# Moving the TensorE filler matmuls from the fast path to just before the branch on the window check

A Trainium2 kernel in raw Bass, reviewed for correctness before it was run.

## The reference

~~~python
import numpy as np
import jax
import jax.numpy as jnp
def _softmax(x, axis=-1):
    return jax.nn.softmax(x, axis=axis)
def _gelu(x):
    return jax.nn.gelu(x, approximate=True)
def _silu(x):
    return jax.nn.silu(x)
def _sigmoid(x):
    return jax.nn.sigmoid(x)
def _layernorm(x, axis=-1, eps=1e-05):
    m = jnp.mean(x, axis=axis, keepdims=True)
    v = jnp.var(x, axis=axis, keepdims=True)
    return (x - m) / jnp.sqrt(v + eps)
def _scatter_add(tgt, idx, src, axis=0):
    return tgt.at[idx].add(src)
def _segment_sum(src, seg, n):
    return jax.ops.segment_sum(src, seg, n)
kernel_name = 'mk_gnn_preln_d1_gnn_r8_cd0185'
def setup_inputs(seed: int=0):
    np.random.seed(seed)
    _w = jnp.asarray
    def _rec_inputs():
        import jax
        import jax.numpy as jnp
        _gk = jax.random.key(seed)
        x = -0.0003713 + 1 * jax.random.normal(jax.random.fold_in(_gk, 1), (12500, 128), jnp.float32)
        src = jax.random.randint(jax.random.fold_in(_gk, 2), (200000,), 0, 12500, jnp.int32)
        dst = jax.random.randint(jax.random.fold_in(_gk, 3), (200000,), 0, 12500, jnp.int32)
        _o = jnp.argsort(dst, stable=True)
        src = src[_o]
        dst = dst[_o]
        edge_attr_128 = 5.93493e-05 + 1.00006 * jax.random.normal(jax.random.fold_in(_gk, 11), (200000, 128), jnp.float32)
        return (x, src, dst, edge_attr_128)
    x, src, dst, edge_attr_128 = _rec_inputs()
    def _L0_gnn_setup():
        import jax, jax.numpy as jnp
        import numpy as np
        N_NODES = 12500
        N_EDGES = 75000
        D_NODE = 128
        D_EDGE = 128
        HIDDEN = 128
        LN_EPS = 1e-05
        key = jax.random.key(seed)
        ks = jax.random.split(key, 12)
        x = jax.random.normal(ks[0], (N_NODES, D_NODE), dtype=jnp.float32)
        edge_index = jax.random.randint(ks[1], (2, N_EDGES), 0, N_NODES, dtype=jnp.int64)
        edge_attr = jax.random.normal(ks[2], (N_EDGES, D_EDGE), dtype=jnp.float32)
        in_dim = D_NODE + D_EDGE
        s1 = 1.0 / np.sqrt(in_dim)
        s2 = 1.0 / np.sqrt(HIDDEN)
        W1 = jax.random.uniform(ks[3], (in_dim, HIDDEN), minval=-s1, maxval=s1, dtype=jnp.float32)
        b1 = jax.random.uniform(ks[4], (HIDDEN,), minval=-s1, maxval=s1, dtype=jnp.float32)
        W2 = jax.random.uniform(ks[5], (HIDDEN, HIDDEN), minval=-s2, maxval=s2, dtype=jnp.float32)
        b2 = jax.random.uniform(ks[6], (HIDDEN,), minval=-s2, maxval=s2, dtype=jnp.float32)
        W3 = jax.random.uniform(ks[7], (HIDDEN, D_NODE), minval=-s2, maxval=s2, dtype=jnp.float32)
        b3 = jax.random.uniform(ks[8], (D_NODE,), minval=-s2, maxval=s2, dtype=jnp.float32)
        ln_w = jnp.ones((D_NODE,), dtype=jnp.float32)
        ln_b = jnp.zeros((D_NODE,), dtype=jnp.float32)
        return {'x': x, 'edge_index': edge_index, 'edge_attr': edge_attr, 'W1': W1, 'b1': b1, 'W2': W2, 'b2': b2, 'W3': W3, 'b3': b3, 'ln_w': ln_w, 'ln_b': ln_b}
    _L0_gnn_all = _L0_gnn_setup()
    _L0_gnn_in = {k: v for k, v in _L0_gnn_all.items() if k in ('W1', 'b1', 'W2', 'b2', 'W3', 'b3', 'ln_w', 'ln_b')}
    del _L0_gnn_all
    return {'x': x, 'src': src, 'dst': dst, 'edge_attr_128': edge_attr_128, 'L0_gnn_W1': _L0_gnn_in['W1'], 'L0_gnn_b1': _L0_gnn_in['b1'], 'L0_gnn_W2': _L0_gnn_in['W2'], 'L0_gnn_b2': _L0_gnn_in['b2'], 'L0_gnn_W3': _L0_gnn_in['W3'], 'L0_gnn_b3': _L0_gnn_in['b3'], 'L0_gnn_ln_w': _L0_gnn_in['ln_w'], 'L0_gnn_ln_b': _L0_gnn_in['ln_b']}
def reference(x, src, dst, edge_attr_128, L0_gnn_W1, L0_gnn_b1, L0_gnn_W2, L0_gnn_b2, L0_gnn_W3, L0_gnn_b3, L0_gnn_ln_w, L0_gnn_ln_b):
    import jax
    import jax.numpy as jnp
    def _L0_gnn_ref(x, edge_index, edge_attr, W1, b1, W2, b2, W3, b3, ln_w, ln_b):
        import jax, jax.numpy as jnp
        import numpy as np
        N_NODES = 12500
        N_EDGES = 75000
        D_NODE = 128
        D_EDGE = 128
        HIDDEN = 128
        LN_EPS = 1e-05
        col = edge_index[1]
        agg = jax.ops.segment_sum(edge_attr, col, num_segments=x.shape[0])
        h = jnp.concatenate([x, agg], axis=-1)
        h = jax.nn.relu(h @ W1 + b1)
        h = jax.nn.relu(h @ W2 + b2)
        h = h @ W3 + b3
        mu = jnp.mean(h, axis=-1, keepdims=True)
        var = jnp.mean(jnp.square(h - mu), axis=-1, keepdims=True)
        h = (h - mu) * jax.lax.rsqrt(var + LN_EPS) * ln_w + ln_b
        return h
    edge_index = jnp.stack([src, dst])
    h = jnp.maximum(_layernorm(x, axis=-1), 0.0)
    x = x + _L0_gnn_ref(h, edge_index, edge_attr_128, L0_gnn_W1, L0_gnn_b1, L0_gnn_W2, L0_gnn_b2, L0_gnn_W3, L0_gnn_b3, L0_gnn_ln_w, L0_gnn_ln_b)
    return x
_drawn_inputs = setup_inputs
def setup_inputs(seed=0):
    import zlib
    import numpy as np
    out = dict(_drawn_inputs(seed))
    spreads = {'L0_gnn_ln_w': (1.0, 0.2), 'L0_gnn_ln_b': (0.0, 0.1)}
    factors = {'L0_gnn_b1': 3.368}
    for name, (base, spread) in spreads.items():
        noise = np.random.default_rng([zlib.crc32(name.encode()), seed]).standard_normal(out[name].shape)
        drawn = base * np.exp(spread * noise) if base else spread * noise
        out[name] = jnp.asarray(drawn.astype(out[name].dtype))
    for name, factor in factors.items():
        out[name] = (out[name] * factor).astype(out[name].dtype)
    return out
~~~

## The kernel before

This version passed the check below.

Parts that the change does not touch are left out, as marked.

~~~python
from contextlib import ExitStack
import numpy as np
import concourse.bass as bass
from concourse import mybir
F32 = mybir.dt.float32
I32 = mybir.dt.int32
ALU = mybir.AluOpType
ACT = mybir.ActivationFunctionType
AX = mybir.AxisListType
P = 128
NODES, EDGES, D = 12500, 200000, 128
EPS = 1e-5
PER = 3
CHUNK = P * PER
WIN = 32
QC = P // WIN
HALF = QC // 2
LANDED = 2 * 16
QUAD = QC * CHUNK
QUADS = EDGES // QUAD
CHUNKS = QUADS * QC
TAIL0 = EDGES - CHUNK
DONE = CHUNKS * CHUNK - TAIL0
OCT = 2 * QC
GROUPS = NODES // CHUNK
LAST = GROUPS
LAST0 = GROUPS * CHUNK
LAST_PER = 2
LAST_N = NODES - LAST0
LAST_P = LAST_N // LAST_PER
LAST_CUT = LAST_P // 16 * 16
LAST_PARTS = ((0, LAST_CUT), (LAST_CUT, LAST_P))
ROWT = -(-(CHUNKS + 1) // P)
LROW = CHUNKS - (ROWT - 1) * P
NCOL = ROWT * P
RING = 8
SLACK = 96
NODES_PER_CHUNK = 24
BANK = 512
WINDOWS = -(-NODES // BANK)
AGG = WINDOWS * BANK
BLOCK = 12
BLOCKS = EDGES // (P * BLOCK)
REST = EDGES - BLOCKS * P * BLOCK
RP = 64
RC = REST // RP
TRIPLES = BLOCKS * BLOCK // 3 + 2
XAHEAD = 3
AHEAD = 6
UNDERWAY = 3
OUT_PARTS = ((0, 48), (48, 96), (96, P))
STEPS = GROUPS - 1
ROUNDS = (STEPS - 3) // 2
LEVEL_FROM = 2
STORED_EARLY = 8
WTS = 6 * 16
def gnn_kernel(nc, x, dst, edges, w1, b1, w2, b2, w3, b3, lnw, lnb, out):
    assert GROUPS == 32 and QUADS == 4 * STEPS + AHEAD and LAST_P * LAST_PER == LAST_N and RC * RP == REST
    with ExitStack() as ctx:
        def sb(name, shape, dt=F32):
            return ctx.enter_context(nc.sbuf_tensor(name, shape, dt))
        def sem(name):
            return ctx.enter_context(nc.semaphore(name))
        ring = sb("ring", [P, RING, QC * PER * D])
        agg = sb("agg", [P, AGG])
        xs = sb("xs", [P, GROUPS * CHUNK + LAST_PER * D])
        dst_i = sb("dst_i", [P, ROWT, CHUNK], I32)
        local = sb("local", [P, ROWT * CHUNK])
        local3 = local[:, :].rearrange("p (t k) -> p t k", t=ROWT)
        local_t = sb("local_t", [P, PER, NCOL])
        onehot = sb("onehot", [P, 2, OCT, PER, WIN])
        part = sb("part", [P, 2, D])
        place = sb("place", [P, 2, P])
        iota = sb("iota", [P, BANK])
        ident = sb("ident", [P, P])
        pidx = sb("pidx", [P, 1])
        widx = sb("widx", [P, 1])
        least = sb("least", [P, ROWT])
        turn = sb("turn", [P, ROWT])
        span = sb("span", [P, ROWT])
        least_row = sb("least_row", [1, NCOL])
        base_i = sb("base_i", [1, 3 + QUADS + 1 + 2], I32)
        row_at = sb("row_at", [P, QUADS + 1])
        rows_at = sb("rows_at", [P, AHEAD])
        excess = sb("excess", [P, 5])
        excess1 = sb("excess1", [P, 1])
        worst = sb("worst", [1, 1])
        flag_i = sb("flag_i", [1, 1], I32)
        signs = sb("signs", [1, 2, P])
        eps = sb("eps", [P, 1])
        root = sb("root", [P, 1])
        w1x = sb("w1x", [P, P])
        w1a = sb("w1a", [P, P])
        w2s = sb("w2s", [P, P])
        w3s = sb("w3s", [P, P])
        b1s = sb("b1s", [P, 1])
        b2s = sb("b2s", [P, 1])
        vec_row = sb("vec_row", [1, 3, D])
        vecs = sb("vecs", [P, 3, D])
        b3s, lnws, lnbs = (vecs[:, k, :] for k in range(3))
        x_stats = sb("x_stats", [P, PER, 6])
        x_mv = sb("x_mv", [P, PER, 2])
        x_std = sb("x_std", [P, PER])
        x_rstd = sb("x_rstd", [P, PER])
        x_shift = sb("x_shift", [P, PER])
        h = sb("h", [P, PER, D])
        h_t = sb("h_t", [P, CHUNK])
        h_last_t = sb("h_last_t", [P, LAST_N])
        hid1 = sb("hid1", [P, CHUNK])
        hid2 = sb("hid2", [P, PER, P])
        y = sb("y", [P, PER, D])
        z = sb("z", [P, PER, D])
        y_stats = sb("y_stats", [P, PER, 6])
        y_mv = sb("y_mv", [P, PER, 2])
        y_std = sb("y_std", [P, PER])
        y_rstd = sb("y_rstd", [P, PER])
        y_last_rstd = sb("y_last_rstd", [P, LAST_PER])
        def bank(name):
            return ctx.enter_context(nc.psum_tensor(name, [P, BANK], F32))
        part_ps = [bank("part_ps0"), bank("part_ps1")]
        place_ps = [bank("place_ps0"), bank("place_ps1")]
        ht_ps, hid1_ps, hid2_ps, y_ps = bank("ht_ps"), bank("hid1_ps"), bank("hid2_ps"), bank("y_ps")
        y_last_ps = part_ps[1]
        dst_padded = sem("dst_padded")
        dst_loaded = sem("dst_loaded")
        x_loaded = [sem("x_loaded_even"), sem("x_loaded_odd")]
        last_x_loaded = sem("last_x_loaded")
        wts_loaded = sem("wts_loaded")
        vec_loaded = sem("vec_loaded")
        vec_spread = sem("vec_spread")
        vecs_ready = sem("vecs_ready")
        iotas_ready = sem("iotas_ready")
        widx_ready = sem("widx_ready")
        eps_ready = sem("eps_ready")
        ident_ready = sem("ident_ready")
        agg_zeroed = sem("agg_zeroed")
        least_ready = sem("least_ready")
        local_ready = sem("local_ready")
        span_ready = sem("span_ready")
        least_t_done = sem("least_t_done")
        least_row_ready = sem("least_row_ready")
        local_t_done = sem("local_t_done")
        local_t_ready = sem("local_t_ready")
        tail_masked = sem("tail_masked")
        base_ready = sem("base_ready")
        row_at_done = sem("row_at_done")
        row_at_ready = sem("row_at_ready")
        excess_ready = sem("excess_ready")
        excess_t_done = sem("excess_t_done")
        worst_ready = sem("worst_ready")
        flag_ready = sem("flag_ready")
        edges_loaded = [sem(f"edges_loaded{k}") for k in range(RING)]
        onehot_ready = sem("onehot_ready")
        seg_done = sem("seg_done")
        part_copied = sem("part_copied")
        rows_ready = sem("rows_ready")
        place_ready = sem("place_ready")
        placed = sem("placed")
        added = sem("added")
        sp_went_on = sem("sp_went_on")
        dve_went_on = sem("dve_went_on")
        pool_went_on = sem("pool_went_on")
        dst2_loaded = sem("dst2_loaded")
        dst2_ready = sem("dst2_ready")
        block_loaded = [sem("block_loaded0"), sem("block_loaded1")]
        rest_loaded = sem("rest_loaded")
        block_done = sem("block_done")
        dense_ready = sem("dense_ready")
        dense_used = sem("dense_used")
        zeros_ready = sem("zeros_ready")
        window_done = sem("window_done")
        window_free = sem("window_free")
        x_stats_done = sem("x_stats_done")
        x_mv_ready = sem("x_mv_ready")
        x_std_ready = sem("x_std_ready")
        x_rstd_done = sem("x_rstd_done")
        x_shift_ready = sem("x_shift_ready")
        h_ready = sem("h_ready")
        h_transposed = sem("h_transposed")
        ht_ready = sem("ht_ready")
        x_biased = sem("x_biased")
        hid1_done = sem("hid1_done")
        hid1_ready = sem("hid1_ready")
        hid2_done = sem("hid2_done")
        hid2_ready = sem("hid2_ready")
        y_done = sem("y_done")
        y_evacuated = sem("y_evacuated")
        y_stats_done = sem("y_stats_done")
        y_mv_ready = sem("y_mv_ready")
        y_std_ready = sem("y_std_ready")
        y_rstd_done = sem("y_rstd_done")
# ... lines 192 to 221 left out
        with nc.Block() as block:
            @block.sync
            def _(sp):
# ... lines 225 to 269 left out
                def fast():
# ... lines 271 to 286 left out
                        step(2 * t + 1, 1, t)
                        step(2 * t + 2, 0, t + 1)
                    with sp.Fori(LEVEL_FROM, ROUNDS - STORED_EARLY) as t:
                        step(2 * t + 1, 1, t, level=True)
                        step(2 * t + 2, 0, t + 1, level=True)
                    with sp.Fori(ROUNDS - STORED_EARLY, ROUNDS) as t:
                        g = t - (ROUNDS - STORED_EARLY)
                        step(2 * t + 1, 1, t, g, {0: 0, 3: 1})
                        step(2 * t + 2, 0, t + 1, g, {2: 2})
                    sp.wait_ge(seg_done, QUADS - RING + 1)
                    tail = QUADS % RING
                    sp.dma_start(ring[:, tail, 0:PER * D],
                                 edges[TAIL0:EDGES, :].rearrange("(p j) f -> p (j f)", j=PER)).then_inc(edges_loaded[tail], 16)
                    pairs = (GROUPS - 2 - STORED_EARLY) // 2
                    for k in range(pairs):
                        store_two(STORED_EARLY + 2 * k)
                    for g in range(STORED_EARLY + 2 * pairs, GROUPS - 1):
                        store(g)
                    store_last(GROUPS)
                    singles = GROUPS - STORED_EARLY - 2 * pairs
                    sp.wait_ge(stored, 16 * (len(OUT_PARTS) * STORED_EARLY + pairs + singles + len(LAST_PARTS)))
                def general():
                    d2 = dst_i[:, :, :].rearrange("p t k -> p (t k)")
                    sp.dma_start(d2[:, 0:BLOCKS * BLOCK].rearrange("p (b c) -> p b c", c=BLOCK),
                                 dst[0:BLOCKS * P * BLOCK].rearrange("(b p c) -> p b c", p=P, c=BLOCK)
                                 ).then_inc(dst2_loaded, 16)
                    sp.dma_start(d2[0:RP, BLOCKS * BLOCK:BLOCKS * BLOCK + RC],
                                 dst[EDGES - REST:EDGES].rearrange("(p c) -> p c", c=RC)).then_inc(dst2_loaded, 16)
                    for k in range(RING):
                        sp.wait_ge(edges_loaded[k], LANDED)
                    sp.dma_start(ring[0:RP, 4, 0:RC * D],
                                 edges[EDGES - REST:EDGES, :].rearrange("(p c) f -> p (c f)", c=RC)).then_inc(rest_loaded, 16)
                    with sp.Fori(0, WINDOWS) as w:
                        with sp.Fori(0, BLOCKS // 2) as b:
                            for par in range(2):
                                sp.wait_ge(block_done, w * BLOCKS + 2 * b + par + 1)
                                sp.dma_start(ring[:, par, :],
                                             edges[bass.ds((2 * b + par) * P * BLOCK, P * BLOCK), :]
                                             .rearrange("(p c) f -> p (c f)", c=BLOCK)).then_inc(block_loaded[par], 16)
                    load_x(XAHEAD, XAHEAD % 2, XAHEAD // 2)
                    with sp.Fori(2, GROUPS // 2) as t:
                        load_x(2 * t, 0, t)
                        load_x(2 * t + 1, 1, t)
                    with sp.Fori(0, GROUPS) as g:
                        store(g)
                    store_last(GROUPS + 1)
                    sp.wait_ge(stored, 16 * (GROUPS + len(LAST_PARTS)))
                branch(sp, fast, general)
            @block.tensor
            def _(pe):
                pe.wait_ge(ident_ready, 1)
                pe.wait_ge(vec_loaded, 3 * 16)
                nc.tensor.matmul(y_ps[:, 0:3 * D], signs[0:1, 0, :], vec_row[0:1, :, :].rearrange("o k f -> o (k f)"),
                                 start=True, stop=True).then_inc(vec_spread, 1)
                pe.wait_ge(least_ready, 1)
                for t in range(ROWT):
                    row = part_ps[t // 4][0:1, (t % 4) * P:(t % 4 + 1) * P]
                    last = nc.tensor.matmul(row, least[:, t:t + 1], ident[:, :], start=True, stop=True)
                last.then_inc(least_t_done, 1)
                pe.wait_ge(local_ready, 1)
                banks = [ht_ps, hid1_ps, hid2_ps]
                for t in range(ROWT):
                    if t >= len(banks):
                        pe.wait_ge(local_t_ready, t - len(banks) + 1)
                    for j in range(PER):
                        last = nc.tensor.transpose(banks[t % 3][:, j * P:(j + 1) * P], local3[:, t, j::PER], ident[:, :])
                    last.then_inc(local_t_done, 1)
                pe.wait_ge(least_row_ready, 1)
                for s in range(QC):
                    o = place_ps[0][s * WIN:(s + 1) * WIN, 0:QUADS + 1]
                    nc.tensor.matmul(o, signs[0:1, 0, 0:WIN], least_row[0:1, s:s + 4 * QUADS + 1:QC], start=True, stop=False)
                    last = nc.tensor.matmul(o, signs[0:1, 1, 0:WIN], least_row[0:1, 0:4 * QUADS + 1:QC], start=False, stop=True)
                last.then_inc(row_at_done, 1)
                def seg(q, par_q, load_count, oct_ready=None):
                    slot = par_q % RING
                    pe.wait_ge(edges_loaded[slot], load_count)
                    if oct_ready is not None:
                        pe.wait_ge(onehot_ready, oct_ready)
                    e = ring_slot(slot)
                    oct_par, first = (par_q // 2) % 2, (par_q % 2) * QC
                    for j in range(PER):
                        for s in range(QC):
                            last = nc.tensor.matmul(part_ps[par_q % 2][s * WIN:(s + 1) * WIN, 0:D],
                                                    onehot[:, oct_par, first + s, j, :],
                                                    e[:, s, j * D:(j + 1) * D], start=(j == 0), stop=(j == PER - 1))
                    last.then_inc(seg_done, 1)
                def put(q, par_q, rows=P, free=True):
                    pe.wait_ge(part_copied, q + 1)
                    pe.wait_ge(place_ready, q + 1)
                    if free:
                        pe.wait_ge(added, q - 1)
                    nc.tensor.matmul(place_ps[par_q % 2][:, 0:P], part[0:rows, par_q % 2, :], place[0:rows, par_q % 2, :],
                                     start=True, stop=True).then_inc(placed, 1)
                def transpose_h(g):
                    rows, per = shape(g)
                    pe.wait_ge(h_ready, nth(g))
                    if rows == P:
                        pe.wait_ge(ht_ready, nth(g) - 1)
                    for j in range(per):
                        last = nc.tensor.transpose(ht_ps[:, j * rows:(j + 1) * rows], h[0:rows, j, :], ident[0:rows, 0:rows])
                    last.then_inc(h_transposed, 1)
                def layer1_x(g):
                    n = shape(g)[0] * shape(g)[1]
                    pe.wait_ge(ht_ready, nth(g))
                    t = h_t if n == CHUNK else h_last_t
                    nc.tensor.matmul(hid1_ps[:, 0:n], w1x[:, :], t[:, :], start=True, stop=False)
                def layer1_sums(g, sums=None):
                    n = shape(g)[0] * shape(g)[1]
                    if sums is not None:
                        pe.wait_ge(added, sums)
                    nc.tensor.matmul(hid1_ps[:, 0:n], w1a[:, :], agg[:, bass.ds(g * CHUNK, n)],
                                     start=False, stop=True).then_inc(hid1_done, 1)
                def layer1(g, sums=None):
                    layer1_x(g)
                    layer1_sums(g, sums)
                def layer2(g):
                    n = shape(g)[0] * shape(g)[1]
                    pe.wait_ge(hid1_ready, g + 1)
                    nc.tensor.matmul(hid2_ps[:, 0:n], w2s[:, :], hid1[:, 0:n], start=True, stop=True).then_inc(hid2_done, 1)
                def layer3(g):
                    pe.wait_ge(hid2_ready, g + 1)
                    pe.wait_ge(y_evacuated, g + 1)
                    for j in range(PER):
                        last = nc.tensor.matmul(y_ps[:, j * D:(j + 1) * D], hid2[:, j, :], w3s[:, :], start=True, stop=True)
                    last.then_inc(y_done, 1)
                def layer3_last_bias():
                    nc.tensor.matmul(y_last_ps[0:LAST_P, 0:LAST_PER * D].rearrange("p (j f) -> p j f", j=LAST_PER),
                                     signs[0:1, 0, 0:LAST_P],
                                     b3s[0:1, :].unsqueeze(1).to_broadcast([1, LAST_PER, D]), start=True, stop=False)
                def layer3_last():
                    pe.wait_ge(hid2_ready, LAST + 1)
                    for j in range(LAST_PER):
                        last = nc.tensor.matmul(y_last_ps[0:LAST_P, j * D:(j + 1) * D], hid2[:, j, 0:LAST_P], w3s[:, :],
                                                start=False, stop=j == LAST_PER - 1)
                    last.then_inc(y_done, 1)
                for q in range(2):
                    seg(q, q, LANDED, 1)
                transpose_h(LAST)
                pe.wait_ge(excess_ready, 1)
                nc.tensor.matmul(place_ps[1][0:1, 0:P], excess1[:, 0:1], ident[:, :], start=True, stop=True).then_inc(excess_t_done, 1)
                def fast():
                    for _ in range(20):
                        nc.tensor.matmul(place_ps[1][0:WIN, P:P + WIN], ident[:, 0:WIN], ident[:, 0:WIN], start=True, stop=True)
                    pe.wait_ge(wts_loaded, WTS)
                    for q in range(AHEAD):
                        if q >= 2:
                            pe.wait_ge(part_copied, q - 1)
                            seg(q, q, LANDED, q // 2 + 1)
                        if q >= 1:
                            put(q - 1, q - 1, free=q >= 3)
                    transpose_h(0)
                    def step(i, par, pairs):
                        for k in range(4):
                            turn_q = 4 * par + AHEAD + k
                            q = 4 * i + AHEAD + k
                            seg(q, turn_q, LANDED * (pairs + turn_q // RING + 1),
                                2 * i + AHEAD // 2 + k // 2 + 1 if k % 2 == 0 else None)
                            put(q - 1, turn_q - 1)
                            if k == 0:
                                layer1(i, 4 * i + AHEAD - 1)
                            elif k == 1:
                                layer2(i)
                            elif k == 2:
                                layer3(i)
                            else:
                                transpose_h(i + 1)
                    with pe.Fori(0, (STEPS - 1) // 2) as t:
                        step(2 * t, 0, t)
                        step(2 * t + 1, 1, t)
                    q, g = QUADS - 4, GROUPS - 2
                    def loads_of(quad):
                        return LANDED * (quad // RING + 1)
                    layer1_x(g)
                    seg(q, q, loads_of(q), q // 2 + 1)
                    put(q - 1, q - 1)
                    layer1_sums(g, q - 1)
                    put(q, q)
                    transpose_h(g + 1)
                    seg(q + 1, q + 1, loads_of(q + 1))
                    layer2(g)
                    put(q + 1, q + 1)
                    layer1_x(g + 1)
                    seg(q + 2, q + 2, loads_of(q + 2), q // 2 + 2)
                    layer3(g)
                    put(q + 2, q + 2)
                    seg(q + 3, q + 3, loads_of(q + 3))
                    layer1_sums(g + 1, QUADS - 1)
                    put(q + 3, q + 3)
                    slot = QUADS % RING
                    pe.wait_ge(onehot_ready, QUADS // 2 + 1)
                    pe.wait_ge(edges_loaded[slot], loads_of(QUADS) - LANDED + 16)
                    for j in range(PER):
                        last = nc.tensor.matmul(part_ps[QUADS % 2][0:WIN, 0:D], onehot[:, (QUADS // 2) % 2, 0, j, :],
                                                ring[:, slot, j * D:(j + 1) * D], start=(j == 0), stop=(j == PER - 1))
                    last.then_inc(seg_done, 1)
                    layer2(g + 1)
                    layer1_x(LAST)
                    put(QUADS, QUADS, rows=WIN)
                    layer3_last_bias()
                    layer3(g + 1)
                    layer1_sums(LAST, QUADS + 1)
                    layer2(LAST)
                    layer3_last()
                def general():
                    pe.wait_ge(wts_loaded, WTS)
                    pe.wait_ge(zeros_ready, 1)
                    pe.wait_ge(rest_loaded, 16)
                    acc = part_ps[0]
                    def triple(lhs, n, par, count, stop=False):
                        pe.wait_ge(dense_ready, count)
                        for c in range(n):
                            rows = lhs(c).shape[0]
                            last = nc.tensor.matmul(acc[:, :], lhs(c), ring[0:rows, 2 + par, c * BANK:(c + 1) * BANK],
                                                    start=False, stop=stop and c == n - 1)
                        last.then_inc(dense_used, 1)
                        return last
                    with pe.Fori(0, WINDOWS) as w:
                        pe.wait_ge(window_free, w + 1)
                        nc.tensor.matmul(acc[:, :], place[:, 0, :], iota[:, :], start=True, stop=False)
                        with pe.Fori(0, BLOCKS // 2) as b:
                            for par in range(2):
                                pe.wait_ge(block_loaded[par], w * (8 * BLOCKS) + b * 16 + 16)
                                for k in range(BLOCK // 3):
                                    triple(lambda c: ring[:, par, (3 * k + c) * D:(3 * k + c + 1) * D], 3, k % 2,
                                           w * TRIPLES + b * (2 * BLOCK // 3) + par * (BLOCK // 3) + k + 1)
                                nc.tensor.matmul(place_ps[0][0:1, 0:1], ident[:, 0:1], ident[:, 0:1],
                                                 start=True, stop=True).then_inc(block_done, 1)
                        triple(lambda c: ring[0:RP, 4, c * D:(c + 1) * D], 3, 0, w * TRIPLES + TRIPLES - 1)
                        triple(lambda c: ring[0:RP, 4, (3 + c) * D:(4 + c) * D], RC - 3, 1, w * TRIPLES + TRIPLES, stop=True)
                        nc.tensor.matmul(place_ps[0][0:1, 0:1], ident[:, 0:1], ident[:, 0:1],
                                         start=True, stop=True).then_inc(window_done, 1)
                    pe.wait_ge(window_free, WINDOWS + 1)
                    with pe.Fori(0, GROUPS) as g:
                        transpose_h(g)
                        layer1(g)
                        layer2(g)
                        layer3(g)
                    layer1(LAST)
                    layer2(LAST)
                    layer3_last_bias()
                    layer3_last()
                branch(pe, fast, general)
            @block.scalar
            def _(act):
                for k, a in enumerate((b3, lnw, lnb)):
                    act.dma_start(vec_row[0:1, k, :], a.rearrange("(o f) -> o f", o=1)).then_inc(vec_loaded, 16)
                act.wait_ge(eps_ready, 1)
                nc.scalar.activation(root[:, :], eps[:, :], ACT.Sqrt)
                act.wait_ge(dst_loaded, 3 * 16)
                for t, a in ((w1x, w1[0:P, :]), (w1a, w1[P:2 * P, :]), (w2s, w2), (w3s, w3),
                             (b1s, b1.rearrange("(p o) -> p o", o=1)), (b2s, b2.rearrange("(p o) -> p o", o=1))):
                    act.dma_start(t[:, :], a).then_inc(wts_loaded, 16)
                act.wait_ge(vec_spread, 1)
                nc.scalar.activation(vecs[:, :, :], y_ps[:, 0:3 * D].rearrange("p (k f) -> p k f", k=3), ACT.Copy).then_inc(vecs_ready, 1)
                act.wait_ge(least_t_done, 1)
                nc.scalar.activation(least_row[0:1, 0:4 * P], part_ps[0][0:1, :], ACT.Copy)
                nc.scalar.activation(least_row[0:1, 4 * P:NCOL], part_ps[1][0:1, 0:NCOL - 4 * P], ACT.Copy).then_inc(least_row_ready, 1)
                banks = [ht_ps, hid1_ps, hid2_ps]
                for t in range(ROWT):
                    act.wait_ge(local_t_done, t + 1)
                    nc.scalar.activation(local_t[:, :, t * P:(t + 1) * P],
                                         banks[t % 3][:, 0:CHUNK].rearrange("p (j s) -> p j s", j=PER), ACT.Copy
                                         ).then_inc(local_t_ready, 1)
                def copy_part(q, par_q, rows=P):
                    act.wait_ge(seg_done, q + 1)
                    nc.scalar.activation(part[0:rows, par_q % 2, :], part_ps[par_q % 2][0:rows, 0:D], ACT.Copy
                                         ).then_inc(part_copied, 1)
                def x_sqrt(g):
                    rows, per = shape(g)
                    act.wait_ge(x_mv_ready, nth(g))
                    nc.scalar.activation(x_std[0:rows, 0:per], x_mv[0:rows, 0:per, 1], ACT.Sqrt, bias=eps[0:rows, 0:1]
                                         ).then_inc(x_std_ready, 1)
                def normalise(g):
                    rows, per = shape(g)
                    act.wait_ge(x_shift_ready, nth(g))
                    for j in range(per):
                        last = nc.scalar.activation(h[0:rows, j, :], xg(g, j), ACT.Relu, bias=x_shift[0:rows, j:j + 1],
                                                    scale=x_rstd[0:rows, j:j + 1])
                    last.then_inc(h_ready, 1)
                def copy_ht(g):
                    rows, per = shape(g)
                    act.wait_ge(h_transposed, nth(g))
                    t = h_t if rows == P else h_last_t
# ... lines 570 to 589 left out
                def fast():
# ... lines 591 to 598 left out
                    def step(i, first=False, more_x=False):
# ... lines 600 to 611 left out
                        if more_x:
                            x_sqrt(i + 2)
                            normalise(i + 2)
                    step(0, first=True)
                    with act.Fori(1, STEPS - 2) as i:
                        step(i)
                    step(STEPS - 2, more_x=True)
                    q, g = QUADS - 4, GROUPS - 2
                    copy_part(q, q)
# ... lines 621 to 628 left out
                    y_sqrt(g)
                    copy_part(QUADS, QUADS, rows=WIN)
                    relu2(g + 1)
                    relu1(LAST)
# ... lines 633 to 655 left out
            def _(pool):
                kw = dict(allow_small_or_imprecise_dtypes=True)
                nc.gpsimd.iota(iota[:, :], [[1, BANK]], base=0, channel_multiplier=0, **kw)
                nc.gpsimd.iota(pidx[:, :], [[0, 1]], base=0, channel_multiplier=1, **kw)
# ... lines 660 to 663 left out
                def rows_of(q, n, made):
                    if made:
                        pool.wait_ge(place_ready, q)
                    nc.gpsimd.tensor_copy(rows_at[:, 0:n], row_at[:, bass.ds(q, n)]).then_inc(rows_ready, 1)
                def placement(q, par_q, k, count, free=True):
                    if k == 0:
                        pool.wait_ge(rows_ready, count)
# ... lines 671 to 683 left out
                def fast():
# ... lines 685 to 690 left out
                    def step(i):
                        rows_of(4 * i + AHEAD, 4, True)
                        for k in range(4):
                            placement(4 * i + AHEAD + k, k, k, i + 2)
                        bias_x(i + 1)
                    with pool.Fori(0, STEPS) as i:
                        step(i)
                    rows_of(QUADS, 1, True)
                    placement(QUADS, QUADS, 0, STEPS + 2)
                    g = GROUPS - 1
# ... lines 701 to 709 left out
            def _(dve):
# ... lines 711 to 727 left out
                def shift_x(g):
                    rows, per = shape(g)
                    dve.wait_ge(x_rstd_done, nth(g))
                    nc.vector.scalar_tensor_tensor(x_shift[0:rows, 0:per], x_mv[0:rows, 0:per, 0], -1.0, x_rstd[0:rows, 0:per],
                                                   ALU.mult, ALU.mult).then_inc(x_shift_ready, 1)
                def make_onehot(m, par, free=True):
                    if free:
                        dve.wait_ge(seg_done, 2 * m - 2)
                    nc.vector.tensor_tensor(
                        onehot[:, par % 2, :, :, :],
                        iota[:, 0:WIN].unsqueeze(1).unsqueeze(1).to_broadcast([P, OCT, PER, WIN]),
                        local_t[:, :, bass.ds(m * OCT, OCT)].rearrange("p j s -> p s j").unsqueeze(3).to_broadcast([P, OCT, PER, WIN]),
                        ALU.is_equal).then_inc(onehot_ready, 1)
                nc.vector.memset(dst_i[:, ROWT - 1, :], 0).then_inc(dst_padded, 1)
# ... lines 742 to 747 left out
                dve.wait_ge(iotas_ready, 1)
                nc.vector.tensor_scalar(ident[:, :], iota[:, 0:P], pidx[:, 0:1], None, ALU.is_equal).then_inc(ident_ready, 1)
                for s in range(QC):
                    rows = slice(s * WIN, (s + 1) * WIN)
                    last = nc.vector.tensor_scalar(widx[rows, :], pidx[rows, :], float(s * WIN), None, ALU.subtract)
                last.then_inc(widx_ready, 1)
                dve.wait_ge(dst_loaded, 3 * 16)
# ... lines 755 to 768 left out
                dve.wait_ge(row_at_done, 1)
                nc.vector.tensor_scalar(row_at[:, :], place_ps[0][:, 0:QUADS + 1], widx[:, 0:1], None, ALU.add).then_inc(row_at_ready, 1)
                dve.wait_ge(span_ready, 1)
                dve.wait_ge(row_at_ready, 1)
# ... lines 773 to 777 left out
                dve.wait_ge(span_ready, 2)
                nc.vector.tensor_scalar(excess[:, 0:1], excess[:, 0:1], float(WIN - 1), None, ALU.subtract)
                nc.vector.tensor_scalar(excess[:, 1:2], excess[:, 1:2], float(P - 1), None, ALU.subtract)
                nc.vector.tensor_scalar(excess[:, 2:3], excess[:, 2:3], -1.0, None, ALU.mult).then_inc(span_ready, 1)
# ... lines 782 to 789 left out
                dve.wait_ge(excess_t_done, 1)
                nc.vector.tensor_reduce(worst[:, :], place_ps[1][0:1, 0:P], AX.X, ALU.max).then_inc(worst_ready, 1)
                dve.wait_ge(worst_ready, 1)
                nc.vector.tensor_scalar(flag_i[:, :], worst[:, :], 0.0, None, ALU.is_le).then_inc(flag_ready, 1)
# ... lines 794 to 798 left out
                def add(q, par_q, base):
# ... lines 800 to 802 left out
                    v = agg[:, bass.ds(base, P)]
                    nc.vector.tensor_tensor(v, place_ps[par_q % 2][:, 0:P], v, ALU.add).then_inc(added, 1)
                def take_y(g):
                    dve.wait_ge(y_done, g + 1)
# ... lines 807 to 860 left out
                def fast():
# ... lines 862 to 877 left out
                    def step(i, par, pairs, first=False, more_x=False):
# ... lines 879 to 904 left out
                        if not first:
                            scale_y(i - 1)
                            output(i - 1)
                    step(0, 0, 0, first=True)
                    with dve.Fori(0, (STEPS - 3) // 2) as t:
                        step(2 * t + 1, 1, t)
                        step(2 * t + 2, 0, t + 1)
                    step(STEPS - 2, 1, (STEPS - 2) // 2, more_x=True)
                    q, g = QUADS - 4, GROUPS - 2
                    make_onehot(q // 2 + 1, 0)
# ... lines 915 to 986 left out
_INS = ["x", "dst", "edge_attr_128", "L0_gnn_W1", "L0_gnn_b1", "L0_gnn_W2", "L0_gnn_b2", "L0_gnn_W3", "L0_gnn_b3",
        "L0_gnn_ln_w", "L0_gnn_ln_b"]
def kernel(**inputs):
# ... lines 990 to 993 left out
    for name in _INS:
        a = np.ascontiguousarray(inputs[name])
        arrays[f"in_{name}"] = a
        args.append(nc.dram_tensor(f"in_{name}", a.shape, mybir.dt.from_np(a.dtype), kind="ExternalInput").ap())
    args.append(nc.dram_tensor("out_x", (NODES, D), F32, kind="ExternalOutput").ap())
# ... lines 999 to 1002 left out
~~~

## The change

The kernel chooses at run time between a fast and a general path, and TensorE idles while VectorE reduces the excess row to a flag and the engines read it. The change names the number of filler matmuls `SPARE = 20` and issues them straight after the transpose of `excess1`, ahead of the branch. They fill the idle stretch and keep the PE clock up, so the fast path reaches its first useful matmuls sooner. Their output goes to columns `P:P + WIN` of `place_ps[1]`, away from the row being reduced, and is never read.

~~~diff
--- before.py
+++ after.py
@@ -47,8 +47,9 @@
 TRIPLES = BLOCKS * BLOCK // 3 + 2
 XAHEAD = 3
 AHEAD = 6
 UNDERWAY = 3
+SPARE = 20
 OUT_PARTS = ((0, 48), (48, 96), (96, P))
 STEPS = GROUPS - 1
 ROUNDS = (STEPS - 3) // 2
 LEVEL_FROM = 2
@@ -423,11 +424,11 @@
                     seg(q, q, LANDED, 1)
                 transpose_h(LAST)
                 pe.wait_ge(excess_ready, 1)
                 nc.tensor.matmul(place_ps[1][0:1, 0:P], excess1[:, 0:1], ident[:, :], start=True, stop=True).then_inc(excess_t_done, 1)
+                for _ in range(SPARE):
+                    nc.tensor.matmul(place_ps[1][0:WIN, P:P + WIN], ident[:, 0:WIN], ident[:, 0:WIN], start=True, stop=True)
                 def fast():
-                    for _ in range(20):
-                        nc.tensor.matmul(place_ps[1][0:WIN, P:P + WIN], ident[:, 0:WIN], ident[:, 0:WIN], start=True, stop=True)
                     pe.wait_ge(wts_loaded, WTS)
                     for q in range(AHEAD):
                         if q >= 2:
                             pe.wait_ge(part_copied, q - 1)
~~~

## The check

The check is the build for the chip, then a run in the instruction-level simulator with its race detector on. The run must end, and the outputs must be finite and agree with the reference within bounds. The ways it can end:

A. it passes
B. a data race: two accesses to the same memory (SBUF, PSUM or DRAM) that nothing orders, a PSUM bank conflict among them
C. a semaphore race: a wait that different increments can meet, or an increment or clear that is not ordered with a wait and can change what the wait sees
D. deadlock or hang: instructions wait on each other for ever, whether the build finds the cycle, the simulator stops, or the run times out
E. NaN or inf turns up in an output or on the way
F. wrong values: finite, but they differ from the reference by more than the check allows
G. a read of memory that was never written or still holds another tile's data, or an access out of bounds
H. the build refuses the kernel: no space, an operand or instruction that the hardware rules do not allow, or a check of the builder such as low-precision accumulation
I. the chip stops the program with an error

## The review, before the run

**What moved.** The only change in execution is the position of 20 matmuls in the PE stream. Before, they ran inside `fast()`, behind `branch(pe, fast, general)`. The branch helper is not shown, but the choice needs `flag_i`, and DVE signals `flag_ready` only after its reduce of `place_ps[1]`. Now they run directly behind the matmul that increments `excess_t_done`.

**`place_ps[1]`, the place of least trust.** PE writes the transposed row with `nc.tensor.matmul(place_ps[1][0:1, 0:P], excess1[:, 0:1], ...).then_inc(excess_t_done, 1)`. DVE answers with `dve.wait_ge(excess_t_done, 1)` and `nc.vector.tensor_reduce(worst[:, :], place_ps[1][0:1, 0:P], AX.X, ALU.max)`.

That wait orders the reduce after the transpose only. The 20 fillers come later in PE order, carry no increment and wait for nothing. Nothing orders them against the reduce in either direction.

Each filler writes `place_ps[1][0:WIN, P:P + WIN]`, which is partitions 0–31 and columns 128–159. The reduce reads partition 0, columns 0–127. The bytes are disjoint, but `place_ps[1]` is one `[P, BANK]` fp32 tensor of 512 columns, exactly one 2 KiB bank. Both accesses therefore fall in one bank and in quadrant 0.

The Trainium skill's "PSUM — Partial Sum Buffer" page says a TensorE write and a VectorE access to one bank and quadrant at the same time collide even at disjoint columns. It asks for semaphores by bank and quadrant, not by address.

The overlap is also likely in time. The reduce becomes eligible as soon as the transpose completes, which is when the fillers begin. At the skill's floor of about 25 ns per small matmul, twenty take at least 500 ns. The 128-element PSUM reduce fits inside that span.

In the old order, reduce, `worst_ready`, `flag_ready` and the branch preceded the first filler, so the bank was quiet.

**Does anything else close the gap?** No. PE's next wait after the fillers is in the branch, which is too late. `excess_ready` is met before the transpose and says nothing about the reduce.

**Checked and found safe.**
- Data: `start=True` clears written-bits over the bank, not the values. The `least` transposes already do this four times in `part_ps[0]` before ACT reads the whole row.
- Semaphore counts: the fillers increment nothing, so `excess_t_done`, `placed`, `seg_done` and the loop counts keep their values on both paths.
- Deadlock: no wait is added, and DVE still receives `excess_t_done` from the same instruction.
- `ident`: PE has waited for `ident_ready`, and the fillers only read it.
- Later use of the bank: `put(1, 1)` writes `place_ps[1][:, 0:P]` in PE order behind the fillers, and DVE's `add` waits for `placed`.
- `place_ps[0]`: DVE's read for `row_at` precedes `excess_ready`, and the fillers do not touch that bank.
- General path: it now also runs the fillers; nothing there reads columns 128–159 of `place_ps[1]`.
- Build: operands, shapes and dtypes are those of the version that passed; only the trip count became a constant.

**Remaining doubt.** A detector that compared only byte ranges would see no overlap, and the values would come out right. The rest of the visible code never has two engines unordered in one bank: `part_ps` and `place_ps` alternate behind waits on `seg_done`, `part_copied`, `placed` and `added`, and `local_t_ready` guards the transpose banks that the loop reuses. So the earlier pass is no evidence that such a conflict is tolerated.

The repair is to write the fillers to a bank no other engine is reading at that point, such as `place_ps[0]`, or to hold them behind DVE's `worst_ready`.

Chances: A 0.21, B 0.73, C 0.01, D 0.01, E 0.005, F 0.01, G 0.01, H 0.01, I 0.005.

Forecast: B.

## The result

The version failed with a data race.

~~~text
PsumBankConflict: PSUM bank conflict (core 0): DVE READ(place_ps1) and the earlier PE WRITE(place_ps1) both use PSUM bank 3, partitions 0-31, and nothing orders them: the earlier instruction is PE instruction #67 and engine DVE is only synchronized with PE instructions through #56. Two engines may not access one 2048-byte PSUM bank within the same 32-partition quadrant at the same time, reads included and whether or not their bytes overlap (here partitions 0-31 on PE and 0-0 on DVE): the bank is one single-ported RAM per partition and the hardware does not arbitrate. On trn2 the NEFF runs to completion and NRT reports TRAINIUM_NC_ERROR_TYPE_PSUM_COLLISION (NRT_EXEC_COMPLETED_WITH_ERR, code 1004), a colliding read can return corrupted data and a colliding Activation or DVE write is mostly dropped; measured for every pairing of a PE write, an Activation read or write and a DVE read or write in one block, clean across quadrants and across banks. Order the two with a semaphore wait, or put them on different banks. (neuron-cc's scheduler fences such pairs, in a pass concourse does not run; Tile serializes the accesses to each PSUM bank.)
Prior Instruction I-1016 :  PE Matmult out=[dt.float32@place_ps1_set+128:[[512, 32], [1, 32]]] in=[dt.float32@ident_set:[[128, 128], [1, 32]], dt.float32@ident_set:[[128, 128], [1, 32]]] start_tensor_calc=True stop_tensor_calc=True tile_size=(128, 32) tile_position=(0, 0) 
Current Instruction I-2063 : DVE TensorReduce wait:S[excess_t_done]>=1 out=[dt.float32@worst_set:[[1, 1], [1, 1]]] in=[dt.float32@place_ps1_set:[[512, 1], [1, 128]]] op=AluOpType.max axis=AxisListType.X  update:S[worst_ready]++1
~~~

## The repair

A later version passed the same check. Against the failing version:

~~~diff
--- before.py
+++ after.py
@@ -419,20 +419,21 @@
                     for j in range(LAST_PER):
                         last = nc.tensor.matmul(y_last_ps[0:LAST_P, j * D:(j + 1) * D], hid2[:, j, 0:LAST_P], w3s[:, :],
                                                 start=False, stop=j == LAST_PER - 1)
                     last.then_inc(y_done, 1)
                 for q in range(2):
                     seg(q, q, LANDED, 1)
                 transpose_h(LAST)
                 pe.wait_ge(excess_ready, 1)
                 nc.tensor.matmul(place_ps[1][0:1, 0:P], excess1[:, 0:1], ident[:, :], start=True, stop=True).then_inc(excess_t_done, 1)
+                pe.wait_ge(local_t_ready, ROWT)
                 for _ in range(SPARE):
-                    nc.tensor.matmul(place_ps[1][0:WIN, P:P + WIN], ident[:, 0:WIN], ident[:, 0:WIN], start=True, stop=True)
+                    nc.tensor.matmul(hid2_ps[0:WIN, 0:WIN], ident[:, 0:WIN], ident[:, 0:WIN], start=True, stop=True)
                 def fast():
                     pe.wait_ge(wts_loaded, WTS)
                     for q in range(AHEAD):
                         if q >= 2:
                             pe.wait_ge(part_copied, q - 1)
                             seg(q, q, LANDED, q // 2 + 1)
                         if q >= 1:
                             put(q - 1, q - 1, free=q >= 3)
                     transpose_h(0)
~~~

## Why

**The fault.** The change put twenty matmuls directly behind the one that signals DVE:

`nc.tensor.matmul(place_ps[1][0:1, 0:P], excess1[:, 0:1], ident[:, :], start=True, stop=True).then_inc(excess_t_done, 1)`

`nc.tensor.matmul(place_ps[1][0:WIN, P:P + WIN], ident[:, 0:WIN], ident[:, 0:WIN], start=True, stop=True)`

DVE waits with `dve.wait_ge(excess_t_done, 1)` and then runs `nc.vector.tensor_reduce(worst[:, :], place_ps[1][0:1, 0:P], AX.X, ALU.max)`. The increment belongs to the first matmul. It says nothing of the twenty behind it, and these wait for nothing. So the fillers and the reduce may run at the same time.

Their bytes are disjoint: the fillers write columns 128–159 and the reduce reads columns 0–127. That does not help. `place_ps[1]` is `[P, BANK]` in fp32 with `BANK = 512`, which is one 2048-byte bank. The fillers write partitions 0–31 and the reduce reads partition 0, so both lie in the first quadrant of that bank.

The message states this case: "both use PSUM bank 3, partitions 0-31, and nothing orders them". The prior instruction is a PE matmul to `place_ps1_set+128` and the current one is the DVE `TensorReduce` with `wait:S[excess_t_done]>=1`. DVE is synchronised with PE through #56, while the conflicting write is #67.

**Why the old place passed.** There the fillers stood inside `fast()`, which PE enters through `branch(pe, fast, general)`. The choice follows `flag_i`, which DVE writes after `worst_ready`, hence after the reduce. The body of `branch` is left out above, so that link is inferred. The earlier pass fits it.

**The repair.** Two lines act together. The filler's destination becomes `hid2_ps[0:WIN, 0:WIN]`, so no filler touches the bank that DVE reduces. This alone removes the reported pair.

The new bank has an earlier reader of its own. `banks = [ht_ps, hid1_ps, hid2_ps]` serves the `local_t` transposes, and ACT copies each result out. `CHUNKS` is 520, so `ROWT` is 5, and `hid2_ps` is used at `t = 2` only. ACT's copy of it gives the third increment of `local_t_ready`. The last wait PE makes on that semaphore in its own loop is at `t = 4`, for a count of 2, which does not cover that copy. The added `pe.wait_ge(local_t_ready, ROWT)` waits for all five copies. It cannot block for ever: ACT signals `least_row_ready`, for which PE has already waited, directly before these copies, and the copies themselves wait only for `local_t_done`, whose five increments stand earlier in PE's stream.

The new bank cures the reported fault; the wait orders the fillers after ACT's read of that bank. The move ahead of the branch and the constant `SPARE` remain in the passing version, so neither was wrong in itself.

**Not settled.** Whether the added wait is strictly needed is open. `onehot_ready` or `excess_ready` may already order ACT's copy before the fillers through lines left out above. The new destination without the wait was not run. Keeping `place_ps[1]` and holding the fillers behind `worst_ready` should also order the pair, but would start them only after the reduce; not run. No run shows what the move gains in time.

## On a chip

Yes, it could do harm: by the Trainium skill's "PSUM — Partial Sum Buffer", overlapping accesses of two engines to one bank and quadrant raise `PSUM_COLLISION` (the run ends with status 1004), and the colliding read mostly returns wrong data, even at disjoint columns. Here the read yields `worst` and from it `flag_i`, so a wrong maximum could also send the engines that branch on it down the wrong path. This rests on the skill page, the tool message and the code; no chip run is shown, and whether the two would overlap in a given run depends on timing.

## The review in hindsight

The review was right in letter and in cause. The deciding step was to ask what `excess_t_done` covers: "That wait orders the reduce after the transpose only." It then compared the two accesses by bank and quadrant where the column ranges alone would have looked safe, and closed the last escape by finding that PE's next wait comes after the fillers.

Its repair names two ways out. Holding the fillers behind `worst_ready` follows from the visible code. The other, `place_ps[0]`, rests on the statement that "DVE's read for `row_at` precedes `excess_ready`", while the line that increments `excess_ready` is left out above. That is likely but not shown. The passing version chose `hid2_ps` and put an explicit wait before it, so neither `place_ps[0]` nor the hold behind `worst_ready` was run.

## What to carry to other kernels

When PE work is moved earlier or added behind a matmul that signals another engine, list which other engines read or write the same PSUM bank in the same 32-partition quadrant, and find the semaphore that orders each pair. Disjoint columns do not make the accesses safe, and an increment on a matmul says nothing of the matmuls issued behind it. When scratch output is sent to another bank, look for that bank's earlier readers and writers on other engines too, and find the wait that covers each of them.
